# A change to a kernel

A Trainium2 kernel in raw Bass. Each change is traced through the code before it is run; then its result is given, and at the end why.

## The inputs

From the reference program:

~~~python
kernel_name = 'mk_seq_preln_d1_jaxref_r8_0cb931'
~~~

The reference program's inputs, by name, type and shape:

~~~text
L0_attn_x: float32 [4, 512, 128]
L0_attn_W_B: float32 [128, 128]
L0_attn_b_B: float32 [128]
L0_attn_W_C: float32 [128, 128]
L0_attn_b_C: float32 [128]
L0_attn_W_dt1: float32 [128, 32]
L0_attn_b_dt1: float32 [32]
L0_attn_W_dt2: float32 [32, 128]
L0_attn_b_dt2: float32 [128]
L0_attn_omega_base: float32 [128]
L0_attn_D: float32 [128]
L0_attn_W_out: float32 [128, 128]
L0_attn_b_out: float32 [128]
L0_ffn_Wr: float32 [8, 128]
L0_ffn_W1: float32 [8, 512, 128]
L0_ffn_W2: float32 [8, 128, 512]
L0_ffn_W3: float32 [8, 512, 128]
~~~

## The kernel

This version passes the check below. Parts that the changes do not touch are left out, as marked.

~~~python
from contextlib import ExitStack
import math
import numpy as np
import concourse.bass as bass
from concourse import mybir
P = 128
F32 = mybir.dt.float32
F32R = mybir.dt.float32r
BF16 = mybir.dt.bfloat16
I32 = mybir.dt.int32
U32 = mybir.dt.uint32
ALU = mybir.AluOpType
ACT = mybir.ActivationFunctionType
AX = mybir.AxisListType
BATCH, SEQ, DIM = 4, 512, 128
TOKENS = BATCH * SEQ
NT = TOKENS // P
TB = SEQ // P
EXPERTS, FF = 8, 512
# ... lines 20 to 31 stand in the diff
        def sb(name, shape, dt=F32):
            return ctx.enter_context(nc.sbuf_tensor(name, shape, dt))
        def sem(name):
            return ctx.enter_context(nc.semaphore(name))
        bank = [ctx.enter_context(nc.psum_tensor(f"bank{i}", [P, 512], F32)) for i in range(8)]
        wB, wC, wO = sb("wB", [P, DIM]), sb("wC", [P, DIM]), sb("wO", [P, DIM])
        wd1t, wd2, bd1 = sb("wd1t", [32, DIM]), sb("wd2", [32, DIM]), sb("bd1", [32, 1])
        wdt, bdt = sb("wdt", [P, DIM]), sb("bdt", [P, 1])
        wR = sb("wR", [P, EXPERTS])
        w_e0 = sb("w_e0", [P, 3 * FF])
# ... lines 42 to 58 stand in the diff
        xnT = sb("xnT", [P, TOKENS])
        one = sb("one", [P, SEQ])
        x2 = xt
        xn2 = sb("xn2", [P, TB, DIM])
# ... lines 63 to 85 stand in the diff
        HELD = 5
        with ExitStack() as early:
            def eb(name, shape, dt=F32):
                return early.enter_context(nc.sbuf_tensor(name, shape, dt))
            eb("held", [P, HELD * SPLIT])
            r_pos = eb("r_pos", [P, TOKENS])
            r_log = eb("r_log", [P, TOKENS])
            r_abs, cum, kph, tph = (eb(n, [P, SEQ]) for n in ("r_abs", "cum", "kph", "tph"))
            names = ("nf", "naf", "sn", "cs", "cc", "csn", "mr", "mi", "ret")
            nf, naf, sn, cs, cc, csn, mr, mi, ret = (eb(n, [P, SEQ]) for n in names)
            cont = eb("cont", [P, TOKENS])
            CmT = eb("CmT", [P, TOKENS])
        wx = sb("wx", [P, NE, 2, 3 * FF], F32R)
        xs = sb("xs", [P, 2, ROW])
        xh, xl = sb("xh", [P, 2, P], F32R), sb("xl", [P, 2, P], F32R)
        hN = sb("hN", [P, 2, FF])
        hh, hl = sb("hh", [P, 2, FF], F32R), sb("hl", [P, 2, FF], F32R)
        ys = sb("ys", [P, TILES * DIM])
        s_xb = [sem(f"s_x{b}") for b in range(BATCH)]
# ... lines 105 to 124 stand in the diff
        xs_T, xh_ready, xl_ready, hh_ready, dgate, dh1_mm, dh_mm, dsil, dh, dh_T, hl_ready, dy_mm, dy, dtok = (
            sem(n) for n in ("xs_T", "xh_ready", "xl_ready", "hh_ready", "dgate", "dh1_mm", "dh_mm", "dsil", "dh", "dh_T", "hl_ready", "dy_mm", "dy", "dtok"))
        s_out = sem("s_out")
        def batch(t, b):
            return t[:, bass.ds(b * SEQ, SEQ)]
        def tiles(t, b):
            return t[:, bass.ds(b * TB, TB), :]
        def hold(eng):
            eng.wait_ge(c_id, 1)
        scr_tiles = scratch.rearrange("(t p) c -> t p c", p=P)
        block = ctx.enter_context(nc.Block())
        @block.sync
        def _(sp):
            for b in range(BATCH):
                sp.dma_start(xt[:, b * TB:(b + 1) * TB, :],
                             x[b * SEQ:(b + 1) * SEQ, :].rearrange("(j p) d -> p j d", p=P)).then_inc(s_xb[b], 16)
            sp.dma_start(row[:], rows.partition_broadcast(P)).then_inc(s_v, 16)
            sp.wait_ge(s_w, 16 * 8)
            sp.dma_start(w_e0[:], w_ff[:, 0:3 * FF]).then_inc(s_e0, 16)
            def load_expert(e):
                sp.dma_start(stage[:, (e - 1) % 2, :], w_ff[:, e * 3 * FF:(e + 1) * 3 * FF]).then_inc(s_st[(e - 1) % 2], 16)
# ... lines 146 to 160 stand in the diff
            with sp.Fori(1, TILES // 2) as i:
                for q in range(2):
                    t = 2 * i + q
                    sp.wait_ge(xs_T, t - 1)
                    sp.wait_ge(dgate, t - 1)
                    sp.wait_ge(dtok, t - 1)
                    load_tile(t, q)
        @block.gpsimd
        def _(pool):
            pool.memset(ident[:], 0.0).then_inc(c_ones, 1)
            pool.memset(ones_bf[:], 1.0).then_inc(c_ones, 1)
            pool.memset(minus_half[:], -0.5).then_inc(c_ones, 1)
            pool.memset(one[:], 1.0).then_inc(c_ones, 1)
            pool.wait_ge(c_ones, 4)
            pool.affine_select(out=ident[:], in_=ident[:], compare_op=ALU.not_equal, fill=1.0, base=0,
                               pattern=[[-1, P]], channel_multiplier=1).then_inc(c_id, 1)
            pool.affine_select(out=tri[:], in_=ones_bf[:], compare_op=ALU.is_ge, fill=0.0, base=-1,
                               pattern=[[1, P]], channel_multiplier=-1).then_inc(c_pool, 1)
            pool.memset(half_pi[:], math.pi / 2).then_inc(c_pool, 1)
            pool.memset(zrow[:], 0.0).then_inc(zeros_set, 1)
            pool.wait_ge(ln1_var, 1)
# ... lines 182 to 196 stand in the diff
                for q in range(2):
                    b = 2 * i + q
                    pool.tensor_tensor(xnD[:, q, :, :], tiles(xn, b), row[:, 0:1, :].to_broadcast([P, TB, DIM]), ALU.mult).then_inc(pstep, 1)
                    flat = tiles(xt, b)
                    pool.tensor_tensor(flat, flat, row[:, 1:2, :].to_broadcast([P, TB, DIM]), ALU.add).then_inc(pstep, 1)
                    pool.wait_ge(pstep, 2 * b + 2)
                    pool.tensor_tensor(spare[:], minus_half[:, 0:1], minus_half[:, 0:1], ALU.mult)
                    pool.tensor_tensor(flat, flat, xnD[:, q, :, :], ALU.add).then_inc(base_done, 1)
            def low_parts(e):
# ... lines 206 to 223 stand in the diff
                pool.wait_ge(dy, t + 1)
                pool.indirect_dma_start(out, bass.IndirectOffsetOnAxis(ytok[:, t:t + 1], 0),
                                        ys[:, t * DIM:(t + 1) * DIM], None, bounds_check=TOKENS - 1,
                                        oob_is_err=False, compute_op=ALU.add).then_inc(s_out, 16)
            pool.wait_ge(s_out, 16 * TILES)
        @block.scalar
        def _(act):
# ... lines 231 to 264 left out
            def phase(b, first=False):
                act.wait_ge(nf_done, b + 1)
                if not first:
                    act.wait_ge(ret_done, b)
                act.activation(naf[:], nf[:], ACT.Abs).then_inc(naf_done, 1)
                act.activation(sn[:], nf[:], ACT.Sin, scale=-TWO_PI).then_inc(sin_done, 1)
                act.wait_ge(naf_done, b + 1)
                act.activation(cs[:], naf[:], ACT.Sin, scale=-TWO_PI, bias=half_pi[:, 0:1]).then_inc(cos_done, 1)
            def high_parts(e):
                q = (e - 1) % 2
                act.wait_ge(s_st[q], 16 * ((e + 1) // 2))
                act.activation(wx[:, e - 1, 0, :], stage[:, q, :], ACT.Copy).then_inc(w_hi, 1)
            def keep_norm(b, first=False):
                hold(act)
                act.wait_ge(xn2_done, b + 1)
                act.activation(tiles(pay, b)[:, :, 0:DIM], xn2[:], ACT.Copy).then_inc(pay_done, 1)
                hold(act)
                act.wait_ge(xn2_T, b + 1)
                act.activation(batch(xn2T, b), bank[5][:], ACT.Copy).then_inc(xn2T_ready, 1)
                if not first:
                    act.wait_ge(lg_mm, b)
                act.activation(xn2S[:], bank[5][:], ACT.Copy).then_inc(xn2S_ready, 1)
            def silu0(b, k, first=False):
                act.wait_ge(h_mm, KF * b + k + 1)
                if not first or k >= 2:
                    act.wait_ge(h_done, KF * b + k - 1)
                act.activation(sil[:, k % 2, :], bank[2 * (k % 2)][:], ACT.Silu).then_inc(sil_done, 1)
            def keep_y0(b):
# ... lines 293 to 327 stand in the diff
                act.wait_ge(s_xs[q], 16 * (i + 1))
                if not first:
                    act.wait_ge(dh_mm, t - 1)
                act.activation(xh[:, q, :], bank[5][:, 0:P], ACT.Copy).then_inc(xh_ready, 1)
                act.activation(gt[:, bass.ds(t, 1)], xs[:, q, DIM:DIM + 1], ACT.Copy).then_inc(dgate, 1)
# ... lines 333 to 373 left out
        def _(pe):
            mm = pe.matmul
# ... lines 376 to 381 left out
            def turn(b, first=False):
# ... lines 383 to 385 left out
                for j in range(TB):
                    last = pe.transpose(bank[4 * (b % 2)][:, j * P:(j + 1) * P], xn[:, b * TB + j, :], ident[:])
# ... lines 388 to 405 left out
            def out_proj(b, first=False):
                pe.wait_ge(ret_done, b + 1)
                if not first:
                    pe.wait_ge(x2_done, b)
                for j in range(TB):
                    last = mm(bank[4][:, j * DIM:(j + 1) * DIM], ret[:, j * P:(j + 1) * P], wO[:], start=True, stop=True)
                last.then_inc(y_mm, 1)
            def turn2(b, first=False):
                pe.wait_ge(xn2_done, b + 1)
                if not first:
                    pe.wait_ge(xn2S_ready, b)
                for j in range(TB):
                    last = pe.transpose(bank[5][:, j * P:(j + 1) * P], xn2[:, j, :], ident[:])
                last.then_inc(xn2_T, 1)
# ... lines 420 to 426 stand in the diff
            def hidden0(b, k, first=False):
                if not first or k >= 2:
                    pe.wait_ge(h_done, KF * b + k - 1)
                pair = 2 * (k % 2)
                mm(bank[pair][:], w_e0[:, k * P:(k + 1) * P], batch(xn2T, b), start=True, stop=True)
                mm(bank[pair + 1][:], w_e0[:, FF + k * P:FF + (k + 1) * P], batch(xn2T, b), start=True, stop=True).then_inc(h_mm, 1)
            def down0(b, first=False):
                pe.wait_ge(h_done, KF * (b + 1))
                if not first:
                    pe.wait_ge(y0_done, b)
                for j in range(TB):
                    for k in range(KF):
# ... lines 439 to 453 stand in the diff
            pe.wait_ge(s_e0, 16)
# ... lines 455 to 470 stand in the diff
            def turn_x(t, q, i, first=False):
                pe.wait_ge(s_xs[q], 16 * (i + 1))
                if not first:
                    pe.wait_ge(xl_ready, t)
                pe.transpose(bank[5][:, 0:P], xs[:, q, 0:DIM], ident[:]).then_inc(xs_T, 1)
            PARTS = ((0, 0), (1, 0), (0, 1))
            def weights(e, part, at, n):
                return wx[:, bass.ds(e, 1), part, at:at + n].rearrange("p o n -> p (o n)")
            def up(bk, m, e, t, q):
                for n, (low, part) in enumerate(PARTS):
                    last = mm(bank[bk][:], (xh, xl)[low][:, q, :], weights(e, part, m * FF, FF), start=(n == 0), stop=(n == 2))
# ... lines 482 to 484 left out
            def turn_h(t, q, first=False):
# ... lines 486 to 488 left out
                for k in range(KF):
                    last = pe.transpose(bank[4 + 2 * q][:, k * P:(k + 1) * P], hN[:, q, k * P:(k + 1) * P], ident[:])
                last.then_inc(dh_T, 1)
            def down(t, q, first=False):
# ... lines 493 to 497 left out
                for k in range(KF):
                    for low, part in PARTS:
                        last = mm(bank[7][:, 0:DIM], (hh, hl)[low][:, q, k * P:(k + 1) * P],
# ... lines 501 to 527 left out
            t = TILES - 1
            tile_step(t, 1, 0, more=False)
# ... lines 530 to 534 left out
        def _(dve):
            count = [0]
            def link(ins):
# ... lines 538 to 566 stand in the diff
                dve.wait_ge(abs_done, b + 1)
                dve.tensor_scalar(batch(r_pos, b), bank[1][:], bdt[:, 0:1], 0.0, ALU.add, ALU.max).then_inc(pos_done, 1)
                dve.wait_ge(b_mm, b + 1)
                dve.scalar_tensor_tensor(out=batch(cont, b), in0=bank[2][:], scalar=vec[:, 0:1], in1=batch(xnT, b),
# ... lines 571 to 610 stand in the diff
                dve.wait_ge(y_mm, b + 1)
# ... lines 612 to 742 stand in the diff
                                  ALU.add).then_inc(dtok, 1)
            def low_x(t, q, first=False):
                dve.wait_ge(xh_ready, t + 1)
                if not first:
                    dve.wait_ge(dh_mm, t - 1)
                dve.tensor_tensor(xl[:, q, :], bank[5][:, 0:P], xh[:, q, :].bitcast(F32), ALU.subtract).then_inc(xl_ready, 1)
            def low_h(t, q, first=False):
# ... lines 750 to 752 left out
                dve.tensor_tensor(hl[:, q, :], bank[4 + 2 * q][:], hh[:, q, :].bitcast(F32), ALU.subtract).then_inc(hl_ready, 1)
# ... lines 754 to 783 left out
def kernel(**a):
# ... lines 785 to 789 left out
    put = {
# ... lines 791 to 800 left out
        "w_ff": np.stack([w1.transpose(2, 0, 1), w3.transpose(2, 0, 1),
                          w2.reshape(EXPERTS, DIM, KF, P).transpose(3, 0, 2, 1).reshape(P, EXPERTS, FF)],
                         axis=2).reshape(P, EXPERTS * 3 * FF),
    }
    nc = _bacc.Bacc("TRN2", target_bir_lowering=False, num_devices=1)
    arrays, args = {}, []
    for name, v in put.items():
        v = np.ascontiguousarray(v)
# ... lines 809 to 815 stand in the diff
~~~

## The check

Each version is built for the chip and then run in the instruction-level simulator with its race detector on. The run must end, and the outputs must be finite and agree with the reference within bounds. A version can fail by a data race, a semaphore race, a deadlock, NaN or inf, wrong values, a read of memory that it has not written, or a refusal by the build. The simulator fills memory that was never written with NaN and refuses most reads of bytes that still belong to an earlier tile. The race detector takes semaphore waits and drains, with what follows from them, as order. Queue order serves between TensorE's matmuls and transposes, except in the row-tile case below; on another engine it does not order a compute instruction's write after an earlier compute instruction's read, whatever the distance. It also counts as data races, when nothing orders them, two engines on one PSUM bank and 32-partition quadrant, reads included; two matmuls from different row tiles of one tiling mode into one bank and quadrant; and two Pool instructions in which different Q7 cores both read or both write the same 16 partitions, the cores being counted from each operand's start partition. A wait on an engine's compute instruction covers its earlier compute instructions. Most reads of SBUF or PSUM bytes last written under another tensor's name are refused, padding included.

## Change 1, to the kernel above

~~~diff
--- before.py
+++ after.py
@@ -20,12 +20,15 @@
 NE = EXPERTS - 1
 KF = FF // P
 TILES = (TOKENS + NE * (P - 1)) // P
-SLOTS = TILES * P
+REGION = NT
+TAIL = TILES - TOKENS // P
+SORTED = NE * REGION + TAIL
 ROW = DIM + 2
 TOKENS_OFF = 2 * TOKENS
 EPS = 1e-5
 SET_LN_EXP, SET_SILU_SIN = 6, 18
 MAGIC = 1.5 * 2.0 ** 23
+ZROWS = 2
 TWO_PI = 6.283185
 def build(nc, x, vecs, b_dt1, rows, w_b, w_c, w_dt1t, w_dt2, w_out, w_rt, w_ff, out, scratch):
     with ExitStack() as ctx:
@@ -42,17 +45,18 @@
         stage = sb("stage", [P, 2, 3 * FF])
         vec = sb("vec", [P, 4])
         turn = sb("turn", [P, 1])
+        RANKS_AT = TB * EXPERTS
         half_pi = sb("half_pi", [P, 1])
         row = sb("row", [P, 2, DIM])
         ident = sb("ident", [P, P])
         tri = sb("tri", [P, P], BF16)
         ones_bf = sb("ones_bf", [P, P], BF16)
-        zrow = sb("zrow", [P, ROW])
+        zrow = sb("zrow", [P, ZROWS * ROW])
         minus_half = sb("minus_half", [P, NT])
         xt = sb("xt", [P, NT, DIM])
         st = sb("st", [P, NT, 6])
-        mean, rstd, vpe = sb("mean", [P, NT]), sb("rstd", [P, NT]), sb("vpe", [P, NT])
-        t_a, t_b, t_c = sb("t_a", [P, NT]), sb("t_b", [P, NT]), sb("t_c", [P, NT])
+        mv = sb("mv", [P, NT, 2])
+        rstd, vpe = sb("rstd", [P, NT]), sb("vpe", [P, NT])
         xn = sb("xn", [P, NT, DIM])
         xnD = sb("xnD", [P, 2, TB, DIM])
         spare = sb("spare", [P, 1])
@@ -63,23 +67,26 @@
         xn2T = xn[:].rearrange("p j d -> p (j d)")
         xn2S = sb("xn2S", [P, SEQ])
         pay = sb("pay", [P, NT, ROW])
-        lg = sb("lg", [P, NT, EXPERTS])
         sil = sb("sil", [P, 2, FF])
         hT0 = sb("hT0", [P, KF, SEQ])
         y0 = xnT[:].rearrange("p (j d) -> p j d", d=DIM)
-        ex, eq, oh, pos3 = sb("ex", [P, NT, EXPERTS]), sb("eq", [P, NT, NE]), sb("oh", [P, NT, NE]), sb("pos3", [P, NT, NE])
-        oh_bf = sb("oh_bf", [P, NT, NE], BF16)
-        mx8, mx7, zs = sb("mx8", [P, NT]), sb("mx7", [P, NT]), sb("zs", [P, NT])
-        p0, pm, g0 = sb("p0", [P, NT]), sb("pm", [P, NT]), sb("g0", [P, NT])
-        eidx = sb("eidx", [P, NT, NE])
-        tok = sb("tok", [P, NT])
-        tot, carry, fresh = sb("tot", [P, NE, NT]), sb("carry", [P, NE, NT]), sb("fresh", [P, NE, NT])
-        cnt, ntile, tends, tbase = (sb(n, [P, NE]) for n in ("cnt", "ntile", "tends", "tbase"))
-        pos = sb("pos", [P, NT])
+        ex = sb("ex", [P, NT, EXPERTS + 1])
+        eq, pos3 = sb("eq", [P, TB, NE]), sb("pos3", [P, TB, NE])
+        oh = sb("oh", [P, NT, NE], BF16)
+        seen = sb("seen", [P, NE], BF16)
+        seen_b = sb("seen_b", [P, NE])
+        mx8, mx7, mn = sb("mx8", [P, TB]), sb("mx7", [P, TB]), sb("mn", [P, TB])
+        zs, pr, gs = sb("zs", [P, TB]), sb("pr", [P, TB, 2]), sb("gs", [P, TB])
+        g0 = sb("g0", [P, NT])
+        eidx = sb("eidx", [P, TB, NE])
+        starts, magic_starts = sb("starts", [P, NE]), sb("magic_starts", [P, NE])
+        ntile, spare_tiles, tends = (sb(n, [P, NE]) for n in ("ntile", "spare_tiles", "tends"))
+        pos = sb("pos", [P, TB])
         pos_i = sb("pos_i", [P, NT], I32)
         tno = sb("tno", [P, TILES, NE])
-        tcmp, texp = sb("tcmp", [P, TILES, NE]), sb("texp", [P, TILES])
+        tcmp, texp, tskip = sb("tcmp", [P, TILES, NE]), sb("texp", [P, TILES]), sb("tskip", [P, TILES])
         expert_of = sb("expert_of", [P, TILES], I32)
+        place_of = sb("place_of", [P, TILES], I32)
         gt = sb("gt", [P, TILES])
         ytok = sb("ytok", [P, TILES], I32)
         SPLIT = 2 * 3 * FF
@@ -105,20 +112,22 @@
         s_w, s_v, s_e0, s_zero, w_hi, w_lo = (sem(n) for n in ("s_w", "s_v", "s_e0", "s_zero", "w_hi", "w_lo"))
         s_st = [sem("s_st0"), sem("s_st1")]
         c_ones, c_id, c_pool, c_dve = sem("c_ones"), sem("c_id"), sem("c_pool"), sem("c_dve")
-        zeros_set = sem("zeros_set")
+        zeros_set, seen_set, tok_set = sem("zeros_set"), sem("seen_set"), sem("tok_set")
         wdt_mm, wdt_sb, bdt_sb = sem("wdt_mm"), sem("wdt_sb"), sem("bdt_sb")
         ln1_var, ln1_rstd, dstep = sem("ln1_var"), sem("ln1_rstd"), sem("dstep")
         xn_ready, xn_T, xnT_ready = sem("xn_ready"), sem("xn_T"), sem("xnT_ready")
         dt_mm, b_mm, c_mm = sem("dt_mm"), sem("b_mm"), sem("c_mm")
         pos_done, abs_done, exp_done, log_done = sem("pos_done"), sem("abs_done"), sem("exp_done"), sem("log_done")
         cont_done, cm_done, pstep, base_done = sem("cont_done"), sem("cm_done"), sem("pstep"), sem("base_done")
-        att, nf_done, naf_done, sin_done, cos_done = sem("att"), sem("nf_done"), sem("naf_done"), sem("sin_done"), sem("cos_done")
+        nf_done, naf_done, sin_done, cos_done = sem("nf_done"), sem("naf_done"), sem("sin_done"), sem("cos_done")
         ret_done, y_mm, x2_done = sem("ret_done"), sem("y_mm"), sem("x2_done")
         ln2_var, ln2_rstd, xn2_done = sem("ln2_var"), sem("ln2_rstd"), sem("xn2_done")
-        xn2S_ready, lnstep = sem("xn2S_ready"), sem("lnstep")
-        xn2_T, xn2T_ready, pay_done, lg_mm, lg_done = sem("xn2_T"), sem("xn2T_ready"), sem("pay_done"), sem("lg_mm"), sem("lg_done")
+        xn2S_ready = sem("xn2S_ready")
+        xn2_T, xn2T_ready, pay_done, lg_mm = sem("xn2_T"), sem("xn2T_ready"), sem("pay_done"), sem("lg_mm")
         h_mm, sil_done, h_done, y0_mm, y0_done = sem("h_mm"), sem("sil_done"), sem("h_done"), sem("y0_mm"), sem("y0_done")
-        rt, rt_exp, oh_done, rank_mm, pos_ready, experts_ready = (sem(n) for n in ("rt", "rt_exp", "oh_done", "rank_mm", "pos_ready", "experts_ready"))
+        rt_exp, oh_done, seen_done, rank_mm, rank_read, pos_ready = (
+            sem(n) for n in ("rt_exp", "oh_done", "seen_done", "rank_mm", "rank_read", "pos_ready"))
+        count_mm, experts_ready, places_ready = sem("count_mm"), sem("experts_ready"), sem("places_ready")
         z_ready, pay_gate, s_sort = sem("z_ready"), sem("pay_gate"), sem("s_sort")
         base_out, s_base = sem("base_out"), sem("s_base")
         s_xs = [sem("s_xs0"), sem("s_xs1")]
@@ -146,15 +155,17 @@
             load_expert(1)
             load_expert(2)
             sp.wait_ge(zeros_set, 1)
-            sp.dma_start(scratch.rearrange("(p t) c -> p t c", p=P),
-                         zrow[:].rearrange("p (o c) -> p o c", o=1).to_broadcast([P, TILES, ROW])).then_inc(s_zero, 16)
+            sp.dma_start(scratch.rearrange("(p t c) d -> p t (c d)", p=P, c=ZROWS),
+                         zrow[:].rearrange("p (o c) -> p o c", o=1).to_broadcast([P, SORTED // ZROWS, ZROWS * ROW])).then_inc(s_zero, 16)
             for e in range(3, EXPERTS):
                 sp.wait_ge(w_lo, e - 2)
                 load_expert(e)
             sp.wait_ge(base_out, BATCH)
             sp.dma_start(out.rearrange("(j p) d -> p j d", p=P), y0).then_inc(s_base, 16)
             def load_tile(t, q):
-                sp.dma_start(xs[:, q, :], scr_tiles[t]).then_inc(s_xs[q], 16)
+                place = sp.value_load(place_of[0:1, bass.ds(t, 1)], min_val=0, max_val=SORTED - 1)
+                sp.dma_start(xs[:, q, :], scr_tiles[bass.ds(place, 1)].rearrange("o p c -> (o p) c")).then_inc(s_xs[q], 16)
+            sp.wait_ge(places_ready, 1)
             sp.wait_ge(s_sort, 16 * NT)
             for t in range(2):
                 load_tile(t, t)
@@ -182,15 +193,17 @@
             for b in range(BATCH):
                 of = slice(b * TB, (b + 1) * TB)
                 pool.tensor_tensor(rstd[:, of], vpe[:, of], minus_half[:, of], ALU.pow).then_inc(ln1_rstd, 1)
-            pool.iota(eidx[:], pattern=[[0, NT], [1, NE]], base=0, channel_multiplier=0,
+            pool.iota(eidx[:], pattern=[[0, TB], [1, NE]], base=0, channel_multiplier=0,
                       allow_small_or_imprecise_dtypes=True).then_inc(c_pool, 1)
-            pool.iota(tok[:], pattern=[[P, NT]], base=-TOKENS_OFF, channel_multiplier=1,
+            pool.iota(starts[:], pattern=[[REGION, NE]], base=0, channel_multiplier=0,
                       allow_small_or_imprecise_dtypes=True).then_inc(c_pool, 1)
             pool.iota(tno[:], pattern=[[1, TILES], [0, NE]], base=0, channel_multiplier=0,
                       allow_small_or_imprecise_dtypes=True).then_inc(c_pool, 1)
-            pool.memset(fresh[:], 1.0).then_inc(c_pool, 1)
-            pool.wait_ge(c_pool, 6)
-            pool.memset(fresh[:, :, 0:1], 0.0).then_inc(c_pool, 1)
+            pool.iota(pay[:, :, DIM + 1:DIM + 2], pattern=[[P, NT], [0, 1]], base=-TOKENS_OFF, channel_multiplier=1,
+                      allow_small_or_imprecise_dtypes=True).then_inc(tok_set, 1)
+            pool.wait_ge(c_pool, 5)
+            pool.tensor_copy(seen[:], starts[:]).then_inc(seen_set, 1)
+            pool.tensor_scalar(magic_starts[:], starts[:], MAGIC, None, ALU.add).then_inc(seen_set, 1)
             pool.wait_ge(s_v, 16)
             pool.wait_ge(xn_ready, BATCH)
             with pool.Fori(0, BATCH // 2) as i:
@@ -206,18 +219,26 @@
                 pool.wait_ge(w_hi, e)
                 pool.tensor_tensor(wx[:, e - 1, 1, :], stage[:, (e - 1) % 2, :],
                                    wx[:, e - 1, 0, :].bitcast(F32), ALU.subtract).then_inc(w_lo, 1)
-            for b, experts in enumerate(((1, 2), (), (3, 4), (5, 6, 7))):
+            def sort_rows(b):
+                pool.wait_ge(pay_gate, b + 1)
+                pool.wait_ge(pay_done, b + 1)
+                pool.wait_ge(pos_ready, b + 1)
+                for j in range(b * TB, (b + 1) * TB):
+                    pool.indirect_dma_start(scratch, bass.IndirectOffsetOnAxis(pos_i[:, j:j + 1], 0),
+                                            pay[:, j, :], None).then_inc(s_sort, 16)
+            low_parts(1)
+            for b, experts in enumerate(((2, 3), (4,), (5,), (6,))):
                 pool.wait_ge(ln2_var, b + 1)
                 pool.tensor_tensor(rstd[:, 0:TB], vpe[:, 0:TB], minus_half[:, 0:TB], ALU.pow).then_inc(ln2_rstd, 1)
+                if b == 1:
+                    pool.wait_ge(tok_set, 1)
+                    pool.wait_ge(s_zero, 16)
+                if b:
+                    sort_rows(b - 1)
                 for e in experts:
                     low_parts(e)
-            pool.wait_ge(pay_gate, 2)
-            pool.wait_ge(pay_done, BATCH)
-            pool.wait_ge(pos_ready, 1)
-            pool.wait_ge(s_zero, 16)
-            for j in range(NT):
-                pool.indirect_dma_start(scratch, bass.IndirectOffsetOnAxis(pos_i[:, j:j + 1], 0),
-                                        pay[:, j, :], None).then_inc(s_sort, 16)
+            sort_rows(BATCH - 1)
+            low_parts(7)
             pool.wait_ge(s_base, 16)
             for t in range(TILES):
                 pool.wait_ge(dtok, t + 1)
@@ -293,35 +314,32 @@
                 hold(act)
                 act.wait_ge(y0_mm, b + 1)
                 act.activation(tiles(y0, b), bank[7][:].rearrange("p (j d) -> p j d", j=TB), ACT.Copy).then_inc(y0_done, 1)
+            def exponentials(b):
+                act.wait_ge(z_ready, b + 1)
+                act.activation(tiles(ex, b), tiles(ex, b), ACT.Exp).then_inc(rt_exp, 1)
             act.wait_ge(c_pool, 2)
-            def steady(b, first=False, last=False):
-                silu0(b - 1, 0, first)
-                silu0(b - 1, 1, first)
-                keep_norm(b)
-                if not last:
-                    phase(b + 1)
-                silu0(b - 1, 2, first)
-                silu0(b - 1, 3, first)
-                keep_y0(b - 1)
             phase(0, True)
+            high_parts(1)
             phase(1)
-            high_parts(1)
             high_parts(2)
             keep_norm(0, True)
-            steady(1, first=True)
+            exponentials(0)
             high_parts(3)
-            high_parts(4)
-            for b in range(2, BATCH - 1):
-                steady(b)
-                high_parts(5)
-            high_parts(6)
-            steady(BATCH - 1, last=True)
-            high_parts(7)
-            act.wait_ge(z_ready, 1)
-            act.activation(ex[:], ex[:], ACT.Exp).then_inc(rt_exp, 1)
+            for b in range(1, BATCH):
+                if b + 1 < BATCH:
+                    phase(b + 1)
+                silu0(b - 1, 0, b == 1)
+                silu0(b - 1, 1, b == 1)
+                keep_norm(b)
+                silu0(b - 1, 2, b == 1)
+                silu0(b - 1, 3, b == 1)
+                exponentials(b)
+                keep_y0(b - 1)
+                high_parts(b + 3)
             for k in range(KF):
                 silu0(BATCH - 1, k)
             keep_y0(BATCH - 1)
+            high_parts(7)
             def turn_x(t, q, i, first=False):
                 hold(act)
                 act.wait_ge(xs_T, t + 1)
@@ -420,7 +438,8 @@
             def logits(b, first=False):
                 pe.wait_ge(xn2S_ready, b + 1)
                 if not first:
-                    pe.wait_ge(lg_done, b)
+                    pe.wait_ge(z_ready, b)
+                    pe.wait_ge(rank_read, b)
                 for j in range(TB):
                     last = mm(bank[6][:, j * EXPERTS:(j + 1) * EXPERTS], xn2S[:, j * P:(j + 1) * P], wR[:], start=True, stop=True)
                 last.then_inc(lg_mm, 1)
@@ -439,15 +458,27 @@
                         last = mm(bank[7][:, j * DIM:(j + 1) * DIM], hT0[:, k, j * P:(j + 1) * P],
                                   w_e0[:, 2 * FF + k * DIM:2 * FF + (k + 1) * DIM], start=(k == 0), stop=(k == KF - 1))
                 last.then_inc(y0_mm, 1)
-            def steady(b, first=False):
-                out_proj(b)
-                hidden0(b - 1, 0, first)
-                hidden0(b - 1, 1, first)
-                turn2(b)
-                hidden0(b - 1, 2, first)
-                logits(b)
-                hidden0(b - 1, 3, first)
-                down0(b - 1, first)
+            def ranks(b):
+                pe.wait_ge(oh_done, b + 1)
+                pe.wait_ge(z_ready, b + 1)
+                if b:
+                    pe.wait_ge(seen_done, b)
+                else:
+                    pe.wait_ge(seen_set, 1)
+                at = RANKS_AT
+                past = seen[:].rearrange("p (o e) -> p o e", o=1).to_broadcast([P, TB, NE])
+                mm(bank[6][:, at:at + TB * NE], tri[:], tiles(oh, b), start=True, stop=False)
+                mm(bank[6][:, at:at + TB * NE], ones_bf[:], past, start=False, stop=False)
+                for j in range(TB - 1):
+                    after = oh[:, b * TB + j:b * TB + j + 1, :].to_broadcast([P, TB - 1 - j, NE])
+                    last = mm(bank[6][:, at + (j + 1) * NE:at + TB * NE], ones_bf[:], after, start=False, stop=(j == TB - 2))
+                last.then_inc(rank_mm, 1)
+                if b == BATCH - 1:
+                    at += TB * NE
+                    mm(bank[6][:, at:at + NE], ones_bf[:], seen[:], start=True, stop=False)
+                    for j in range(TB):
+                        last = mm(bank[6][:, at:at + NE], ones_bf[:], oh[:, b * TB + j, :], start=False, stop=(j == TB - 1))
+                    last.then_inc(count_mm, 1)
             out_proj(0, True)
             turn2(0, True)
             logits(0, True)
@@ -455,16 +486,19 @@
             pe.wait_ge(pos_done, BATCH)
             pe.wait_ge(cont_done, BATCH)
             pe.wait_ge(cm_done, BATCH)
-            steady(1, True)
-            with pe.Fori(2, BATCH) as b:
-                steady(b)
+            for b in range(1, BATCH):
+                out_proj(b)
+                hidden0(b - 1, 0, b == 1)
+                ranks(b - 1)
+                hidden0(b - 1, 1, b == 1)
+                turn2(b)
+                hidden0(b - 1, 2, b == 1)
+                logits(b)
+                hidden0(b - 1, 3, b == 1)
+                down0(b - 1, b == 1)
             hidden0(BATCH - 1, 0)
+            ranks(BATCH - 1)
             hidden0(BATCH - 1, 1)
-            pe.wait_ge(oh_done, 1)
-            pe.wait_ge(lg_done, BATCH)
-            flat = oh_bf[:].rearrange("p j e -> p (j e)")
-            mm(bank[6][:, 0:NT * NE], tri[:], flat, start=True, stop=True)
-            mm(bank[6][:, NT * NE:2 * NT * NE], ones_bf[:], flat, start=True, stop=True).then_inc(rank_mm, 1)
             hidden0(BATCH - 1, 2)
             hidden0(BATCH - 1, 3)
             down0(BATCH - 1)
@@ -538,29 +572,24 @@
                 count[0] += 1
                 ins.then_inc(dstep, 1)
                 dve.wait_ge(dstep, count[0])
-            def statistics(n, step):
-                half = [st[:, 0:n, c:c + 1].rearrange("p n o -> p (n o)") for c in (1, 2, 4, 5)]
-                step(dve.tensor_tensor(t_a[:, 0:n], half[0], half[2], ALU.add))
-                step(dve.tensor_tensor(t_b[:, 0:n], half[0], half[2], ALU.subtract))
-                step(dve.tensor_tensor(t_c[:, 0:n], half[1], half[3], ALU.add))
-                step(dve.tensor_tensor(t_b[:, 0:n], t_b[:, 0:n], t_b[:, 0:n], ALU.mult))
-                step(dve.tensor_scalar(mean[:, 0:n], t_a[:, 0:n], 0.5, None, ALU.mult))
-                step(dve.tensor_scalar(t_c[:, 0:n], t_c[:, 0:n], 1.0 / DIM, EPS, ALU.mult, ALU.add))
-                return dve.scalar_tensor_tensor(out=vpe[:, 0:n], in0=t_b[:, 0:n], scalar=0.25, in1=t_c[:, 0:n],
-                                                op0=ALU.mult, op1=ALU.add)
+            def statistics(n):
+                for j in range(n):
+                    last = dve.bn_aggr(mv[:, j, :], st[:, j, :])
+                link(last)
+                return dve.tensor_scalar(vpe[:, 0:n], mv[:, 0:n, 1:2].rearrange("p n o -> p (n o)"), EPS, None, ALU.add)
             for b in range(BATCH):
                 dve.wait_ge(s_xb[b], 16)
                 for j in range(b * TB, (b + 1) * TB):
                     last = dve.bn_stats(st[:, j:j + 1, :], xt[:, j:j + 1, :])
             link(last)
-            statistics(NT, link).then_inc(ln1_var, 1)
+            statistics(NT).then_inc(ln1_var, 1)
             dve.wait_ge(wdt_sb, 1)
             dve.tensor_tensor(bdt[:], bank[1][:, DIM:DIM + 1], vec[:, 2:3], ALU.add).then_inc(bdt_sb, 1)
             dve.tensor_scalar(turn[:], vec[:, 3:4], 1.0 / (2.0 * math.pi), None, ALU.mult).then_inc(c_dve, 1)
             def normalise(b):
                 dve.wait_ge(ln1_rstd, b + 1)
                 for j in range(b * TB, (b + 1) * TB):
-                    last = dve.tensor_scalar(xn[:, j, :], xt[:, j, :], mean[:, j:j + 1], rstd[:, j:j + 1],
+                    last = dve.tensor_scalar(xn[:, j, :], xt[:, j, :], mv[:, j, 0:1], rstd[:, j:j + 1],
                                              ALU.subtract, ALU.mult)
                 last.then_inc(xn_ready, 1)
             def contents(b):
@@ -571,40 +600,30 @@
                                          op0=ALU.add, op1=ALU.mult).then_inc(cont_done, 1)
             for b in range(BATCH):
                 normalise(b)
-            def steps(sem, b, per):
-                n = [0]
-                def step(ins):
-                    n[0] += 1
-                    assert n[0] <= per
-                    ins.then_inc(sem, 1)
-                    dve.wait_ge(sem, per * b + n[0])
-                return step
-            def att_steps(b):
-                return steps(att, b, 9)
-            def phases(b, step, first=False):
+            def phases(b):
                 dve.wait_ge(log_done, b + 1)
-                step(dve.tensor_tensor_scan(cum[:], batch(r_pos, b), batch(r_log, b), 0.0, ALU.add, ALU.add))
+                link(dve.tensor_tensor_scan(cum[:], batch(r_pos, b), batch(r_log, b), 0.0, ALU.add, ALU.add))
                 dve.tensor_scalar(tph[:], cum[:], turn[:, 0:1], None, ALU.mult)
-                step(dve.tensor_scalar(kph[:], cum[:], turn[:, 0:1], MAGIC, ALU.mult, ALU.add))
-                if not first:
+                link(dve.tensor_scalar(kph[:], cum[:], turn[:, 0:1], MAGIC, ALU.mult, ALU.add))
+                if b:
                     dve.wait_ge(sin_done, b)
                     dve.wait_ge(naf_done, b)
                 dve.scalar_tensor_tensor(out=nf[:], in0=kph[:], scalar=MAGIC, in1=tph[:],
                                          op0=ALU.subtract, op1=ALU.subtract).then_inc(nf_done, 1)
-            def memory_sin(b, step):
+            def memory_sin(b):
                 dve.wait_ge(sin_done, b + 1)
-                step(dve.tensor_tensor(csn[:], batch(cont, b), sn[:], ALU.mult))
-                step(dve.tensor_tensor_scan(mi[:], one[:], csn[:], 0.0, ALU.mult, ALU.add))
-            def memory_cos(b, step):
+                link(dve.tensor_tensor(csn[:], batch(cont, b), sn[:], ALU.mult))
+                link(dve.tensor_tensor_scan(mi[:], one[:], csn[:], 0.0, ALU.mult, ALU.add))
+            def memory_cos(b):
                 dve.wait_ge(cos_done, b + 1)
-                step(dve.tensor_tensor(cc[:], batch(cont, b), cs[:], ALU.mult))
-                step(dve.tensor_tensor_scan(mr[:], one[:], cc[:], 0.0, ALU.mult, ALU.add))
-            def retrieve(b, step, first=False):
-                step(dve.tensor_tensor(csn[:], mi[:], sn[:], ALU.mult))
-                step(dve.tensor_tensor(cc[:], mr[:], cs[:], ALU.mult))
-                step(dve.tensor_tensor(mr[:], cc[:], csn[:], ALU.add))
+                link(dve.tensor_tensor(cc[:], batch(cont, b), cs[:], ALU.mult))
+                link(dve.tensor_tensor_scan(mr[:], one[:], cc[:], 0.0, ALU.mult, ALU.add))
+            def retrieve(b):
+                link(dve.tensor_tensor(csn[:], mi[:], sn[:], ALU.mult))
+                link(dve.tensor_tensor(cc[:], mr[:], cs[:], ALU.mult))
+                link(dve.tensor_tensor(mr[:], cc[:], csn[:], ALU.add))
                 dve.wait_ge(cm_done, b + 1)
-                if not first:
+                if b:
                     dve.wait_ge(y_mm, b)
                 dve.tensor_tensor(ret[:], mr[:], batch(CmT, b), ALU.mult).then_inc(ret_done, 1)
             def residual(b):
@@ -612,131 +631,134 @@
                 dve.wait_ge(base_done, b + 1)
                 dve.tensor_tensor(tiles(x2, b), bank[4][:].rearrange("p (j d) -> p j d", j=TB), tiles(xt, b),
                                   ALU.add).then_inc(x2_done, 1)
-                hold(dve)
                 dve.wait_ge(x2_done, b + 1)
                 for j in range(TB):
-                    last = dve.bn_stats(st[:, j:j + 1, :], x2[:, bass.ds(b * TB + j, 1), :])
-                step = steps(lnstep, b, 7)
-                step(last)
-                statistics(TB, step).then_inc(ln2_var, 1)
-            def normalise2(b, first=False):
+                    last = dve.bn_stats(st[:, j:j + 1, :], x2[:, b * TB + j:b * TB + j + 1, :])
+                link(last)
+                statistics(TB).then_inc(ln2_var, 1)
+            def normalise2(b):
                 dve.wait_ge(ln2_rstd, b + 1)
-                if not first:
+                if b:
                     dve.wait_ge(xn2_T, b)
                     dve.wait_ge(pay_done, b)
                 for j in range(TB):
-                    at = bass.ds(b * TB + j, 1)
-                    last = dve.tensor_scalar(xn2[:, j, :], x2[:, at, :].rearrange("p o d -> p (o d)"), mean[:, j:j + 1],
-                                             rstd[:, j:j + 1], ALU.subtract, ALU.mult)
+                    last = dve.tensor_scalar(xn2[:, j, :], x2[:, b * TB + j, :], mv[:, j, 0:1], rstd[:, j:j + 1],
+                                             ALU.subtract, ALU.mult)
                 last.then_inc(xn2_done, 1)
-            def keep_logits(b):
+            def over(t, n):
+                return t[:].rearrange("p (j o) -> p j o", o=1).to_broadcast([P, TB, n])
+            def choose(b):
                 dve.wait_ge(lg_mm, b + 1)
-                dve.tensor_copy(tiles(lg, b), bank[6][:, 0:TB * EXPERTS].rearrange("p (j e) -> p j e", j=TB)).then_inc(lg_done, 1)
-            def hidden0(b, k, first=False):
+                lg = bank[6][:, 0:TB * EXPERTS].rearrange("p (j e) -> p j e", j=TB)
+                chosen = lg[:, :, 1:EXPERTS]
+                link(dve.tensor_reduce(mx7[:], chosen, AX.X, ALU.max))
+                dve.tensor_tensor(mx8[:], lg[:, :, 0:1].rearrange("p j o -> p (j o)"), mx7[:], ALU.max)
+                link(dve.tensor_tensor(eq[:], chosen, over(mx7, NE), ALU.is_equal))
+                dve.tensor_tensor(tiles(ex, b)[:, :, EXPERTS:EXPERTS + 1].rearrange("p j o -> p (j o)"), mx7[:], mx8[:], ALU.subtract)
+                link(dve.scalar_tensor_tensor(out=eq[:], in0=eq[:], scalar=-16.0, in1=eidx[:], op0=ALU.mult, op1=ALU.add))
+                dve.tensor_tensor(tiles(ex, b)[:, :, 0:EXPERTS], lg, over(mx8, EXPERTS), ALU.subtract).then_inc(z_ready, 1)
+                link(dve.tensor_reduce(mn[:], eq[:], AX.X, ALU.min))
+                dve.tensor_tensor(tiles(oh, b), eq[:], over(mn, NE), ALU.is_equal).then_inc(oh_done, 1)
+            def positions(b):
+                dve.wait_ge(rank_mm, b + 1)
+                rank = bank[6][:, RANKS_AT:RANKS_AT + TB * NE].rearrange("p (j e) -> p j e", j=TB)
+                dve.tensor_tensor(pos3[:], rank, tiles(oh, b), ALU.mult).then_inc(rank_read, 1)
+                dve.wait_ge(rank_read, b + 1)
+                link(dve.tensor_reduce(pos[:], pos3[:], AX.X, ALU.add))
+                dve.tensor_copy(pos_i[:, b * TB:(b + 1) * TB], pos[:]).then_inc(pos_ready, 1)
+            def count_seen(b):
+                link(dve.tensor_reduce(seen_b[:], tiles(oh, b).rearrange("p j e -> p e j"), AX.X, ALU.add))
+                dve.tensor_tensor(seen[:], seen[:], seen_b[:], ALU.add).then_inc(seen_done, 1)
+            def gates(b):
+                dve.wait_ge(rt_exp, b + 1)
+                exb = tiles(ex, b)
+                link(dve.tensor_reduce(zs[:], exb[:, :, 0:EXPERTS], AX.X, ALU.add))
+                link(dve.reciprocal(zs[:], zs[:]))
+                for n, c in enumerate((0, EXPERTS)):
+                    last = dve.tensor_tensor(pr[:, :, n:n + 1], exb[:, :, c:c + 1], over(zs, 1), ALU.mult)
+                link(last)
+                two = [pr[:, :, n:n + 1].rearrange("p j o -> p (j o)") for n in range(2)]
+                link(dve.tensor_tensor(gs[:], two[0], two[1], ALU.add))
+                link(dve.tensor_scalar(gs[:], gs[:], 1e-9, None, ALU.max))
+                link(dve.reciprocal(gs[:], gs[:]))
+                dve.tensor_tensor(tiles(pay, b)[:, :, DIM:DIM + 1].rearrange("p j o -> p (j o)"), two[1], gs[:],
+                                  ALU.mult).then_inc(pay_gate, 1)
+                link(dve.tensor_tensor(g0[:, b * TB:(b + 1) * TB], two[0], gs[:], ALU.mult))
+            def hidden0(b, k):
                 dve.wait_ge(sil_done, KF * b + k + 1)
-                if not first and k == 0:
+                if b and k == 0:
                     dve.wait_ge(y0_mm, b)
                 dve.tensor_tensor(hT0[:, k, :], sil[:, k % 2, :], bank[2 * (k % 2) + 1][:], ALU.mult).then_inc(h_done, 1)
-            def steady(b, first=False, last=False):
-                step = att_steps(b + 1)
-                residual(b)
-                hidden0(b - 1, 0, first)
-                normalise2(b)
-                if not last:
-                    phases(b + 1, step)
-                hidden0(b - 1, 1, first)
-                if not last:
-                    memory_sin(b + 1, step)
-                hidden0(b - 1, 2, first)
-                if not last:
-                    memory_cos(b + 1, step)
-                hidden0(b - 1, 3, first)
-                if not last:
-                    retrieve(b + 1, step)
-                keep_logits(b)
+            def add_expert0(b):
+                dve.wait_ge(y0_done, b + 1)
+                for j in range(b * TB, (b + 1) * TB):
+                    last = dve.scalar_tensor_tensor(out=y0[:, j, :], in0=y0[:, j, :], scalar=g0[:, j:j + 1], in1=x2[:, j, :],
+                                                    op0=ALU.mult, op1=ALU.add)
+                last.then_inc(base_out, 1)
             dve.wait_ge(c_dve, 1)
             dve.wait_ge(c_ones, 4)
             contents(0)
             contents(1)
-            step = att_steps(0)
-            phases(0, step, True)
+            phases(0)
             contents(2)
             contents(3)
-            memory_sin(0, step)
-            memory_cos(0, step)
-            retrieve(0, step, True)
-            step = att_steps(1)
-            phases(1, step)
+            memory_sin(0)
+            memory_cos(0)
+            retrieve(0)
+            dve.wait_ge(c_pool, 5)
+            dve.wait_ge(seen_set, 2)
+            phases(1)
             residual(0)
-            normalise2(0, True)
-            memory_sin(1, step)
-            memory_cos(1, step)
-            retrieve(1, step)
-            keep_logits(0)
-            steady(1, first=True)
-            with dve.Fori(2, BATCH - 1) as b:
-                steady(b)
-            steady(BATCH - 1, last=True)
-            def over(t, n):
-                return t[:].rearrange("p (j o) -> p j o", o=1).to_broadcast([P, NT, n])
-            dve.wait_ge(lg_done, BATCH)
-            dve.wait_ge(c_pool, 7)
-            chosen = lg[:, :, 1:EXPERTS]
-            dve.tensor_reduce(mx8[:], lg[:], AX.X, ALU.max)
-            link(dve.tensor_reduce(mx7[:], chosen, AX.X, ALU.max))
-            dve.tensor_tensor(ex[:], lg[:], over(mx8, EXPERTS), ALU.subtract).then_inc(z_ready, 1)
-            link(dve.tensor_tensor(eq[:], chosen, over(mx7, NE), ALU.is_equal))
-            link(dve.scalar_tensor_tensor(out=eq[:], in0=eq[:], scalar=-16.0, in1=eidx[:], op0=ALU.mult, op1=ALU.add))
-            link(dve.tensor_reduce(zs[:], eq[:], AX.X, ALU.min))
-            link(dve.tensor_tensor(oh[:], eq[:], over(zs, NE), ALU.is_equal))
-            dve.tensor_copy(oh_bf[:], oh[:]).then_inc(oh_done, 1)
-            hidden0(BATCH - 1, 0)
-            dve.wait_ge(rank_mm, 1)
-            nn = NT * NE
-            ranks = bank[6][:, 0:nn].rearrange("p (j e) -> p j e", e=NE)
-            link(dve.tensor_copy(tot[:], bank[6][:, nn:2 * nn].rearrange("p (j e) -> p e j", e=NE)))
-            flat = [t[:].rearrange("p e j -> p (e j)") for t in (carry, fresh, tot)]
-            link(dve.tensor_tensor_scan(flat[0], flat[1], flat[2], 0.0, ALU.mult, ALU.add))
-            link(dve.tensor_tensor(carry[:], carry[:], tot[:], ALU.subtract))
-            link(dve.tensor_reduce(cnt[:], tot[:], AX.X, ALU.add))
-            link(dve.tensor_scalar(ntile[:], cnt[:], 1.0 / P, (P - 1.0) / P - 0.5 + 0.5 / P, ALU.mult, ALU.add))
+            normalise2(0)
+            memory_sin(1)
+            memory_cos(1)
+            choose(0)
+            retrieve(1)
+            for b in range(1, BATCH):
+                more = b + 1 < BATCH
+                if more:
+                    phases(b + 1)
+                residual(b)
+                gates(b - 1)
+                hidden0(b - 1, 0)
+                normalise2(b)
+                positions(b - 1)
+                count_seen(b - 1)
+                if more:
+                    memory_sin(b + 1)
+                hidden0(b - 1, 1)
+                if more:
+                    memory_cos(b + 1)
+                hidden0(b - 1, 2)
+                if more:
+                    retrieve(b + 1)
+                choose(b)
+                hidden0(b - 1, 3)
+            b = BATCH - 1
+            positions(b)
+            dve.wait_ge(count_mm, 1)
+            at = RANKS_AT + TB * NE
+            link(dve.tensor_scalar(ntile[:], bank[6][:, at:at + NE], 1.0 / P, (P - 1.0) / P - 0.5 + 0.5 / P, ALU.mult, ALU.add))
             link(dve.tensor_scalar(ntile[:], ntile[:], MAGIC, None, ALU.add))
-            link(dve.tensor_scalar(ntile[:], ntile[:], MAGIC, None, ALU.subtract))
+            link(dve.tensor_tensor(ntile[:], ntile[:], magic_starts[:], ALU.subtract))
+            gates(b)
             link(dve.tensor_tensor_scan(tends[:], one[:, 0:NE], ntile[:], 0.0, ALU.mult, ALU.add))
-            link(dve.tensor_tensor(tbase[:], tends[:], ntile[:], ALU.subtract))
-            link(dve.tensor_tensor(pos3[:], ranks, carry[:].rearrange("p e j -> p j e"), ALU.add))
-            base = tbase[:].rearrange("p (o e) -> p o e", o=1).to_broadcast([P, NT, NE])
-            link(dve.scalar_tensor_tensor(out=pos3[:], in0=base, scalar=float(P), in1=pos3[:], op0=ALU.mult, op1=ALU.add))
-            link(dve.tensor_tensor(pos3[:], pos3[:], oh[:], ALU.mult))
-            link(dve.tensor_reduce(pos[:], pos3[:], AX.X, ALU.add))
-            dve.tensor_copy(pos_i[:], pos[:]).then_inc(pos_ready, 1)
-            dve.wait_ge(rt_exp, 1)
-            link(dve.tensor_reduce(zs[:], ex[:], AX.X, ALU.add))
-            link(dve.reciprocal(zs[:], zs[:]))
-            link(dve.tensor_reduce(pm[:], ex[:, :, 1:EXPERTS], AX.X, ALU.max))
-            link(dve.tensor_tensor(pm[:], pm[:], zs[:], ALU.mult))
-            link(dve.tensor_tensor(p0[:], ex[:, :, 0:1].rearrange("p j o -> p (j o)"), zs[:], ALU.mult))
-            link(dve.tensor_tensor(zs[:], p0[:], pm[:], ALU.add))
-            link(dve.tensor_scalar(zs[:], zs[:], 1e-9, None, ALU.max))
-            link(dve.reciprocal(zs[:], zs[:]))
-            dve.wait_ge(pay_done, BATCH)
-            dve.tensor_tensor(pay[:, :, DIM:DIM + 1].rearrange("p j o -> p (j o)"), pm[:], zs[:], ALU.mult).then_inc(pay_gate, 1)
-            dve.tensor_copy(pay[:, :, DIM + 1:DIM + 2].rearrange("p j o -> p (j o)"), tok[:]).then_inc(pay_gate, 1)
-            link(dve.tensor_tensor(g0[:], p0[:], zs[:], ALU.mult))
-            ends = tends[:].rearrange("p (o e) -> p o e", o=1).to_broadcast([P, TILES, NE])
+            ends, skips = (t[:].rearrange("p (o e) -> p o e", o=1).to_broadcast([P, TILES, NE]) for t in (tends, spare_tiles))
+            dve.tensor_scalar(spare_tiles[:], ntile[:], -1.0, float(REGION), ALU.mult, ALU.add)
             link(dve.tensor_tensor(tcmp[:], tno[:], ends, ALU.is_ge))
             link(dve.tensor_reduce(texp[:], tcmp[:], AX.X, ALU.add))
             dve.tensor_scalar(expert_of[:], texp[:], NE - 1.0, None, ALU.min).then_inc(experts_ready, 1)
-            for k in range(1, KF):
-                hidden0(BATCH - 1, k)
-            dve.wait_ge(y0_done, BATCH)
-            with dve.Fori(0, BATCH) as b:
-                for j in range(TB):
-                    at = bass.ds(b * TB + j, 1)
-                    row_of = [t[:, at, :].rearrange("p o d -> p (o d)") for t in (y0, x2)]
-                    last = dve.scalar_tensor_tensor(out=row_of[0], in0=row_of[0], scalar=g0[:, at], in1=row_of[1],
-                                                    op0=ALU.mult, op1=ALU.add)
-                last.then_inc(base_out, 1)
+            link(dve.tensor_tensor(tcmp[:], tcmp[:], skips, ALU.mult))
+            link(dve.tensor_reduce(tskip[:], tcmp[:], AX.X, ALU.add))
+            dve.tensor_tensor(place_of[:], tskip[:], tno[:, :, 0:1].rearrange("p t o -> p (t o)"), ALU.add).then_inc(places_ready, 1)
+            hidden0(b, 0)
+            hidden0(b, 1)
+            add_expert0(0)
+            hidden0(b, 2)
+            add_expert0(1)
+            hidden0(b, 3)
+            add_expert0(2)
+            add_expert0(3)
             def token(t, q, i):
                 dve.wait_ge(s_xs[q], 16 * (i + 1))
                 dve.tensor_scalar(ytok[:, bass.ds(t, 1)], xs[:, q, DIM + 1:DIM + 2], float(TOKENS_OFF), None,
@@ -809,7 +831,7 @@
         arrays[name + "_in"] = v
         args.append(nc.dram_tensor(name + "_in", v.shape, mybir.dt.from_np(v.dtype), kind="ExternalInput").ap())
     out = nc.dram_tensor("out_0", [TOKENS, DIM], F32, kind="ExternalOutput").ap()
-    scratch = nc.dram_tensor("sorted_rows", [SLOTS, ROW], F32, kind="Internal").ap()
+    scratch = nc.dram_tensor("sorted_rows", [SORTED * P, ROW], F32, kind="Internal").ap()
     build(nc, *args, out, scratch)
     r = _run(nc, [arrays], core_ids=[0])
     return r.results[0]["out_0"].reshape(_OUT)
~~~

### Trace

1. The diff in order.
- Constants: TILES = 2937//128 = 22, REGION 16, TAIL 6, SORTED 118, ZROWS 2.
- Buffers: `mv` replaces mean and t_a to t_c; `ex` is 9 wide; `oh` and `seen` are bf16; `starts`, `magic_starts`, `spare_tiles`, `tskip`, `place_of` are new.
- Semaphores: seen_set, tok_set, seen_done, rank_read, count_mm, places_ready added; att, lnstep, lg_done, rt removed.
- SP: two-row zero fill; `load_tile` reads `place_of` through a register.
- Pool: new iotas, `seen`, `magic_starts`, per-batch `sort_rows`, moved `low_parts`.
- ACT: per-batch `exponentials`, moved `high_parts`.
- PE: `ranks(b)` on bank 6, columns 32:60, and counts at 60:67; logits waits changed.
- DVE: bn_aggr statistics, `choose`, `positions`, `count_seen`, `gates`, place arithmetic, `add_expert0`.
- Scratch: 15104 rows.

2. Is the zero fill the right shape? `"(p t c) d -> p t (c d)"` with p=128, c=2 gives t = 59 = 118//2, rows of 260, and zrow is [P, 260], memset whole. Pool waits `s_zero, 16` before `sort_rows(0)`. Shape and order both hold.

3. Are the positions right? `seen` begins at 0, 16, ..., 96. `ones_bf` sums over 128 partitions, giving 0, 2048, ..., 12288, the region's first row. `tri` adds earlier tokens of the tile, and the `after` matmuls add earlier tiles: j=0 covers 21 columns, j=1 14, j=2 7. `seen` stays at most 96+12 after three batches, which bf16 holds exactly. The first matmul starts the group and covers all 28 columns; the others add where bits are set. Positions are exact.

4. Are the places in range? `ntile` subtracts MAGIC + starts, leaving the rounded-up tile count; a count of 0 gives 0.496, hence 0, and 1 gives 0.504, hence 1. place = t + sum of (16 - ntile) over finished experts = 16e + local tile. Past the end it is t + 112 - total. Every token gets one of the seven, so total is at least 16 and the place at most 21+112-16 = 117 = SORTED-1. The tail 112..117 is zero, so its token becomes 4096 and is skipped. Values are fine.

5. Who writes the new names first? `starts` is c_pool increment 4 and `tno` 5 (tri, half_pi, eidx before), and Pool waits 5 before reading `starts`. DVE waits c_pool 5 and seen_set 2 before `choose(0)`. The token column of `pay` comes from an iota with tok_set, waited on the same engine before sorting. `spare_tiles` is issued before a linked instruction, and that wait covers it. `place_of` is guarded by places_ready. All written before read.

6. Does `mv` reuse race on DVE? `normalise` reads mv columns 0..3 and `residual(0)` rewrites them, with the links of `phases(0)` between. Later, `residual(b)` waits `x2_done, b + 1` on its own instruction, issued after `normalise2(b-1)`. That covers the reads. `vpe` is rewritten only after ln2_rstd was waited. Closed.

7. Can the engines deadlock? ACT `high_parts(3)` needs load 3, hence w_lo 1; Pool's `low_parts(1)` precedes the ln2_var wait. Pool's `low_parts(3)` needs w_hi 3, after `exponentials(0)`, after `choose(0)`, which needs ln2_rstd 1, already given. At b=1, `normalise2(1)` needs ln2_rstd 2, after low 3: available. `ranks(0)` needs oh_done 1. `choose(1)` stands before `hidden0(0,3)`, and ACT's `exponentials(1)` needs only z_ready 2. `high_parts(4)` needs w_lo 2. At the end, `sort_rows(3)` needs pos_ready 4 and pay_gate 4, neither depending on `low_parts(7)`. `high_parts(7)` needs w_lo 5, given in Pool's b=2. No cycle.

8. Bank 6 in the ordinary trips. `choose(b)` reads the logits last in the instruction with z_ready; `ranks(b)` waits `z_ready, b + 1`. `positions(b)` reads columns 32:60 with rank_read; the next PE user of bank 6 for b = 0, 1, 2 is `logits(b+1)`, which waits `rank_read, b` at its own index, i.e. 1, 2, 3. These trips are ordered.

9. Bank 6 in the last trip, b = 3. PE runs `last.then_inc(rank_mm, 1)`, bringing rank_mm to 4, and then goes on inside `if b == BATCH - 1:` to `mm(bank[6][:, at:at + NE], ones_bf[:], seen[:], start=True, stop=False)` and four more matmuls at 60:67. What holds those five back until DVE has read the ranks? No wait stands between. DVE in `positions(3)` does `dve.wait_ge(rank_mm, b + 1)`, satisfied at 4, and then reads `bank[6][:, RANKS_AT:RANKS_AT + TB * NE]`. Its `count_mm` wait comes only after `positions(b)` has been issued. rank_read 4 is waited by DVE alone.

10. Do disjoint columns help? The read covers 32:60 and the writes 60:67, but both cover all 128 partitions of the same 2 KiB bank. The Trainium skill (PSUM, "PSUM bank collisions raise a hardware error") says that a TensorE write and a VectorE access on one bank and quadrant collide even at disjoint columns. The rank_mm wait covers only matmuls up to its own; the count matmuls come later on PE. The read and the writes are unordered, and the old code, with one increment on its last matmul, did not have this gap.

11. Remaining places. `gates(3)` reads ex after rt_exp 4; `add_expert0` waits y0_done and uses a linked g0; the four base_out increments match `base_out, BATCH`. Operands of `choose` take at most one PSUM tensor input each. Nothing else surfaces in these.

12. Weighing: arithmetic, bounds and liveness hold, and the build shows no plain refusal. The one fault is DVE's read of bank 6 in `positions(3)` against PE's count matmuls, unordered on every schedule, and right after the same semaphore release both are ready to run. The forecast is a reported data race on the PSUM bank.

Verdict before the run: it fails with a data race (chance of passing: 6 in 100).

### Result

The version failed with a data race.

~~~text
PsumBankConflict: PSUM bank conflict (core 0): DVE READ(bank6) and the earlier PE WRITE(bank6) both use PSUM bank 6, partitions 0-31, and nothing orders them: the earlier instruction is PE instruction #177 and engine DVE is only synchronized with PE instructions through #172.
Prior Instruction I-1042 :  PE Matmult out=[dt.float32@bank6_set+60:[[512, 128], [1, 7]]] in=[dt.bfloat16@oh_set+105:[[112, 128], [1, 7]], dt.bfloat16@ones_bf_set:[[128, 128], [1, 128]]] start_tensor_calc=False stop_tensor_calc=True tile_size=(128, 128) tile_position=(0, 0)  update:S[count_mm]++1
Current Instruction I-2279 : DVE TensorTensor wait:S[rank_mm]>=4 out=[dt.float32@pos3_set:[[28, 128], [1, 28]]] in=[dt.float32@bank6_set+32:[[512, 128], [1, 28]], dt.bfloat16@oh_set+84:[[112, 128], [1, 28]]] op=AluOpType.mult  update:S[rank_read]++1
~~~

## Trying a fix

Steps 9 and 10 found this fault. DVE's read of bank6+32 is I-2279, freed by rank_mm>=4. I-1042, PE instruction #177, is the last count matmul at +60 (28 + 32), while DVE is synchronized only through #172. The count matmuls need a wait on rank_read 4.

~~~diff
--- before.py
+++ after.py
@@ -475,4 +475,5 @@
                 last.then_inc(rank_mm, 1)
                 if b == BATCH - 1:
+                    pe.wait_ge(rank_read, b + 1)
                     at += TB * NE
                     mm(bank[6][:, at:at + NE], ones_bf[:], seen[:], start=True, stop=False)
~~~

DVE raises rank_read to 4 with its last read of the rank columns, so all five count matmuls now follow it, and count_mm still orders the later DVE read. No cycle arises: positions(3) needs only rank_mm 4 and work that PE issued before. The remaining risk is a second fault that this one hid, above all in the register load of place_of, the dynamic scratch tiles or left-out lines of the expert loop. Chance of passing: 85 in 100.

The patched version passed the check.

The pass confirms that `pe.wait_ge(rank_read, b + 1)` closes the conflict and that the check finds no second fault behind it; the patched version was not run on a chip. It cures the fault. It gives up the overlap of DVE's rank read with the count matmuls, and holds the PE work behind them too. Moving `dve.wait_ge(count_mm, 1)` above the last `positions(b)` would also give an order, untested here.

## Why change 1 failed

The rule is one bank and one 32-partition quadrant, whatever the columns; the check states it, and so does the Trainium skill on PSUM bank collisions. Before the change, the single `rank_mm` increment stood on the last of the two rank matmuls into bank 6, so DVE's wait for it covered both. On a chip the skill says such an overlap raises `PSUM_COLLISION`, and colliding reads mostly return wrong data.

The trace in hindsight. Steps 9 and 10 decided it, and both hold.

Step 6 is false where it says "`vpe` is rewritten only after ln2_rstd was waited". The first rewrite, in `residual(0)`, precedes `normalise2(0)`; it is covered by the `ln1_rstd` waits up to 4 in `normalise`. The later rewrites do follow an `ln2_rstd` wait, so its conclusion stands.

The patched version adds one PE wait and leaves the position and place arithmetic, the new buffers and the Pool and ACT order as they were, so its pass settles the doubts of steps 2 to 5, 7 and 11 for the check.

To carry over. When matmuls are added after the instruction that carries a semaphore increment, check whether the consumer released by it touches the same PSUM bank and quadrant. Disjoint columns, and a second semaphore waited only after that read, do not order the two.
